# A change to a kernel

A Trainium2 kernel in raw Bass for eight cores. Each change is traced through the code before it is run; then its result is given, and at the end why.

## The inputs

From the reference program:

~~~python
kernel_name = 'mk_dlrm_tower_d1_rec_r8_9814b5'
~~~

The reference program's inputs, by name, type and shape, before any split over the cores:

~~~text
dense_ctx: float32 [2048, 16]
ids: int32 [2048, 40]
tbl_0: float32 [12500, 32]
tbl_1: float32 [1250, 32]
tbl_2: float32 [1000, 32]
tbl_3: float32 [12500, 32]
tbl_4: float32 [125000, 32]
tbl_5: float32 [125000, 32]
tbl_6: float32 [1000, 32]
tbl_7: float32 [125000, 32]
tbl_8: float32 [1250, 32]
tbl_9: float32 [1000, 32]
tbl_10: float32 [12500, 32]
tbl_11: float32 [1250, 32]
tbl_12: float32 [125000, 32]
tbl_13: float32 [12500, 32]
tbl_14: float32 [1250, 32]
tbl_15: float32 [1000, 32]
tbl_16: float32 [12500, 32]
tbl_17: float32 [12500, 32]
tbl_18: float32 [125000, 32]
tbl_19: float32 [12500, 32]
tbl_20: float32 [125000, 32]
tbl_21: float32 [1000, 32]
tbl_22: float32 [1000, 32]
tbl_23: float32 [1000, 32]
tbl_24: float32 [12500, 32]
tbl_25: float32 [12500, 32]
tbl_26: float32 [12500, 32]
tbl_27: float32 [1250, 32]
tbl_28: float32 [1000, 32]
tbl_29: float32 [1000, 32]
tbl_30: float32 [1000, 32]
tbl_31: float32 [12500, 32]
tbl_32: float32 [1000, 32]
tbl_33: float32 [1250, 32]
tbl_34: float32 [12500, 32]
tbl_35: float32 [1000, 32]
tbl_36: float32 [1000, 32]
tbl_37: float32 [1250, 32]
tbl_38: float32 [1000, 32]
tbl_39: float32 [12500, 32]
W_top1: float32 [796, 512]
b_top1: float32 [512]
W_top2: float32 [512, 256]
b_top2: float32 [256]
W_top3: float32 [256, 1]
L0_rec_W: float32 [780, 32, 32]
~~~

## The kernel

This version passes the check below. Lines that stand in the diff are not repeated here, as marked.

~~~python
from contextlib import ExitStack
import numpy as np
import concourse.bass as bass
from concourse import mybir
from concourse.alu_op_type import AluOpType as ALU
F32 = mybir.dt.float32
I32 = mybir.dt.int32
ACT = mybir.ActivationFunctionType
CORES = 8
P = 128
FIELDS = 40
DIM = 32
PER = P // DIM
GROUPS = FIELDS // PER
BATCH = 2048
ROWS = BATCH // CORES
BT = ROWS // P
DENSE = 16
H1, H2 = 512, 256
M1, M2 = H1 // P, H2 // P
KIND = "HHGHGHGGGG"
HOT_AT = [n for n in range(GROUPS) if KIND[n] == "H"]
COLD_AT = [n for n in range(GROUPS) if KIND[n] == "G"]
HOT_GROUPS = len(HOT_AT)
SMALL = (2, 6, 9, 15, 21, 22, 23, 28, 29, 30, 32, 35, 36, 38, 1, 8, 11, 14, 27, 33)[:PER * HOT_GROUPS]
SMALL_ROWS = (1000,) * 14 + (1250,) * 6
HOT = len(SMALL)
GROUP_ROWS = [max(SMALL_ROWS[PER * g:PER * (g + 1)]) for g in range(HOT_GROUPS)]
LOW_BITS = [3 if rows <= 8 * P else 4 for rows in GROUP_ROWS]
LOW = [1 << bits for bits in LOW_BITS]
HIGH = [-(-rows // low) for rows, low in zip(GROUP_ROWS, LOW)]
PARTS = [low * DIM // P for low in LOW]
TABLE_COLS = [PER * low * DIM for low in LOW]
TABLE_AT = [sum(TABLE_COLS[:g]) for g in range(HOT_GROUPS + 1)]
COLD = tuple(f for f in range(FIELDS) if f not in SMALL)
ORDER = [0] * FIELDS
for _i, _n in enumerate(HOT_AT):
    ORDER[PER * _n:PER * (_n + 1)] = SMALL[PER * _i:PER * (_i + 1)]
for _i, _n in enumerate(COLD_AT):
    ORDER[PER * _n:PER * (_n + 1)] = COLD[PER * _i:PER * (_i + 1)]
DIAGONAL = (((0, (1, 2)), (2, (3,)), (3, (0,))), ((1, (2, 3)),))
TILES = 4
def all_units():
    halves = [(n, h) for n in range(GROUPS) for h in range(n)]
    at = [[] for _ in range(GROUPS)]
    waiting = []
    for n in range(GROUPS):
        waiting += [(m, h) for m, h in halves if m == n]
        while len(waiting) > 1:
            two = sorted((waiting.pop(0), waiting.pop(0)), key=lambda x: x[1])
            at[n] += [("quad", two, 0), ("quad", two, 1)]
        if n % 2:
            at[n].append(("diagonal", n - 1))
    for half in waiting:
        at[GROUPS - 1].append(("half", half))
    return at
UNITS_AT = all_units()
UNIT_LIST = [u for us in UNITS_AT for u in us]
UNITS = len(UNIT_LIST)
# ... lines 60 to 66 stand in the diff
    if u >= LAST:
        return ZBLOCKS - 1, DIM * j + PER * (u - LAST)
    r = u % TWO_BLOCKS
    return 2 * (u // TWO_BLOCKS) + j % 2, DIM * (2 * (r % 2) + j // 2) + PER * (r // 2)
FIRST_COL = []
_cols = 0
for _u in UNIT_LIST:
    if _u[0] == "quad":
        FIRST_COL.append(_cols if _u[2] == 0 else FIRST_COL[-1])
        _cols += 2 * P if _u[2] == 1 else 0
    else:
# ... lines 78 to 84 stand in the diff
    unit, out = UNIT_LIST[u], []
    for j in range(TILES):
        i, k = divmod(j, 2)
        if unit[0] == "quad":
            n, h = unit[1][k]
            q = 2 * unit[2] + i
            out.append((FIRST_COL[u] + P * k, [(q, PER * n + q, h, range(PER))]))
        elif unit[0] == "half":
            n, h = unit[1]
            out.append((FIRST_COL[u] + P * j, [(j, PER * n + j, h, range(PER))]))
        else:
            n = unit[1] + i
            out.append((FIRST_COL[u] + P * j, [(q, PER * n + q, n, places) for q, places in DIAGONAL[k]]))
    return out
def last_group(u):
    unit = UNIT_LIST[u]
    if unit[0] == "quad":
        return max(n for n, _ in unit[1])
    return unit[1][0] if unit[0] == "half" else unit[1] + 1
PIECE_ENDS = []
for _p in range(PIECES):
    _want = W_COLS * (_p + 1) // PIECES
    PIECE_ENDS.append(min((end_col(u) for u in range(UNITS) if end_col(u) >= _want), default=W_COLS))
PIECE_ENDS[-1] = W_COLS
PIECE_OF = [min(p for p in range(PIECES) if PIECE_ENDS[p] >= end_col(u)) for u in range(UNITS)]
T_RING = 3
# ... lines 111 to 116 stand in the diff
    products = []
    waiting = []
    layer1 = []
    def slot(*what):
        slots.append(what)
        if what[0] in ("hot", "unit"):
            products.append(what)
        return len(slots) - 1
    def drain_two():
        u = waiting.pop(0)
        waiting.pop(0)
        order.append(("drain_units", u))
        if (u + 2) % TWO_BLOCKS == 0 or u + 2 == UNITS:
            blocks = sorted({z_place(u, j)[0] for j in range(TILES)})
            order.append(("zout", blocks))
            layer1.extend([("rest",)] + [("layer1", k, m) for k in blocks for m in range(M1) if m not in LATE])
    def piece_of_layer1():
        if layer1:
            order.append(layer1.pop(0))
    unit = 0
    for n in range(GROUPS):
        if KIND[n] == "H":
            g = HOT_AT.index(n)
            while len(waiting) > 1:
                drain_two()
            order += [("fill_hot", slot("hot", g, 0)), ("fill_hot", slot("hot", g, 1))]
            s = slot("turn", n)
            for part in range(PARTS[g]):
                order.append(("drain_hot", s, g, part))
                if part + 2 < PARTS[g]:
                    order.append(("fill_hot", slot("hot", g, part + 2)))
            order.append(("out", s, n))
# ... lines 149 to 154 stand in the diff
            continue
        ready = [u for m in range(n + 1) for u in range(UNITS) if u >= unit and UNIT_LIST[u] in UNITS_AT[m]]
        while ready:
            if UNIT_LIST[ready[0]][0] == "quad":
                two = [ready.pop(0), ready.pop(0)]
                order.append(("fill_two", [slot("unit", u) for u in two], two))
            else:
                two = [ready.pop(0)]
                order.append(("fill_one", slot("unit", two[0]), two[0]))
            unit += len(two)
            while len(waiting) > 1:
                drain_two()
            piece_of_layer1()
            piece_of_layer1()
# ... lines 169 to 178 stand in the diff
ORDERED, SLOTS, PRODUCTS = steps()
PRODUCT_OF = {what: i for i, what in enumerate(PRODUCTS)}
PRODUCT_SLOT = [SLOTS.index(what) for what in PRODUCTS]
DRAINS = [x for x in ORDERED if x[0] in ("drain_hot", "drain_units")]
DRAIN_OF = {}
for _i, _x in enumerate(DRAINS):
    if _x[0] == "drain_hot":
        DRAIN_OF[PRODUCT_OF["hot", _x[2], _x[3]]] = _i
    else:
        DRAIN_OF[PRODUCT_OF["unit", _x[1]]] = DRAIN_OF[PRODUCT_OF["unit", _x[1] + 1]] = _i
DRAIN_OF_UNITS = {x[1]: i for i, x in enumerate(DRAINS) if x[0] == "drain_units"}
DRAIN_NUMBER = {x[1:]: i for i, x in enumerate(DRAINS)}
# ... lines 191 to 198 stand in the diff
        def ps(name, shape):
            return ctx.enter_context(nc.psum_tensor(name, shape, F32))
# ... lines 201 to 208 stand in the diff
        table = sb("table", [P, TABLE_AT[-1]])
        gathered = sb("gathered", [P, len(COLD_AT), BT, P])
        emb = sb("emb", [P, GROUPS, ROWS])
# ... lines 212 to 219 stand in the diff
        h2 = sb("h2", [P, M2, ROWS])
        y = sb("y_sb", [1, ROWS])
        blank = sb("blank", [P, ROWS])
        blank2 = sb("blank2", [P, 1])
        ident = consts_sb[:, IDENT:IDENT + P]
        sel = consts_sb[:, SEL:SEL + SELS * DIM].rearrange("p (r m) -> p r m", r=SELS)
        fold = consts_sb[:, FOLD:FOLD + DIM]
        row_number = consts_sb[:, ROW:ROW + 1]
        low_number = consts_sb[:, LOWS:LOWS + max(PARTS)]
        b1_sb = consts_sb[:, B1:B1 + M1]
        b2_sb = consts_sb[:, B2:B2 + M2]
        w3_sb = consts_sb[:, W3:W3 + M2]
        t_ps = ps("t_ps", [P, T_RING, TILES, ROWS])
        h1_ps = ps("h1_ps", [P, M1 - len(LATE), ROWS])
        z_ps = ps("z_ps", [P, 2, ROWS])
        idx_loaded = sem("idx_loaded")
        hot_loaded = [sem(f"hot_loaded{g}") for g in range(HOT_GROUPS)]
        consts_loaded = sem("consts_loaded")
        table_loaded = [sem(f"table_loaded{g}") for g in range(HOT_GROUPS)]
        dense_loaded = sem("dense_loaded")
        w_loaded = [sem(f"w_loaded{p}") for p in range(PIECES)]
        w1_loaded = sem("w1_loaded")
        w2_loaded = sem("w2_loaded")
        gather_done = [sem(f"gather_done{i}") for i in range(len(COLD_AT))]
        blank_ready = sem("blank_ready")
        low_ready = sem("low_ready")
        high_ready = sem("high_ready")
        hot_ready = sem("hot_ready")
        t_ready = sem("t_ready")
        p_ready = sem("p_ready")
        drained = sem("drained")
# ... lines 251 to 257 stand in the diff
        y_ready = sem("y_ready")
        y_copied = sem("y_copied")
        y_stored = sem("y_stored")
        block = ctx.enter_context(nc.Block())
        @block.sync
# ... lines 263 to 272 stand in the diff
            def load_weights(p):
                first = PIECE_ENDS[p - 1] if p else 0
                sp.dma_start(w_sb[:, first:PIECE_ENDS[p]], weights[:, first:PIECE_ENDS[p]]).then_inc(w_loaded[p], 16)
            sp.dma_start(idx[:, :, :], ids).then_inc(idx_loaded, 16)
# ... lines 277 to 291 stand in the diff
            for i, n in enumerate(COLD_AT):
                for q in range(PER):
                    k = PER * n + q
                    for t in range(BT):
                        nc.gpsimd.indirect_dma_start(
                            gathered[:, i, t, DIM * q:DIM * (q + 1)], None, tables[ORDER[k]],
                            bass.IndirectOffsetOnAxis(ap=idx[:, t, k:k + 1], axis=0),
                        ).then_inc(gather_done[i], 16)
        @block.tensor
        def _(pe):
            def warm():
                pe.wait_ge(blank_ready, 1)
                for _ in range(WARM):
                    nc.tensor.matmul(z_ps[:, 0, :], blank[:, 0:P], blank[:, :], start=True, stop=True)
            def slot_free(s):
                if s < T_RING:
                    return
# ... lines 309 to 314 stand in the diff
                _, g, part = SLOTS[s]
                slot_free(s)
                if part == 0:
                    pe.wait_ge(table_loaded[g], 16)
                    pe.wait_ge(hot_ready, g + 1)
                for q in range(PER):
                    col = TABLE_AT[g] + LOW[g] * DIM * q + P * part
                    last = nc.tensor.matmul(t_ps[:, s % T_RING, q, :], table[0:HIGH[g], col:col + P],
                                            one_hots[0:HIGH[g], g % 2, q, :], start=True, stop=True)
                last.then_inc(t_ready, 1)
            def drain_hot(s, g, part):
# ... lines 326 to 331 stand in the diff
                    last = nc.tensor.matmul(t_ps[DIM * q:DIM * (q + 1), s % T_RING, 0, :], fold,
                                            prod[:, i % PROD_RING, q, :], start=(part == 0), stop=(part == PARTS[g] - 1))
                last.then_inc(drained, 1)
# ... lines 335 to 341 stand in the diff
                last.then_inc(turned, 1)
            def tile(s, u, j):
                col, fields = tile_pairs(u)[j]
                q, f = fields[0][:2]
# ... lines 346 to 362 stand in the diff
                tile(s[1], u[1], 0)
                tile(s[1], u[1], 2)
                tile(s[0], u[0], 1)
                tile(s[0], u[0], 3).then_inc(t_ready, 1)
                tile(s[1], u[1], 1)
# ... lines 368 to 374 stand in the diff
                if u < LAST:
                    r = u % TWO_BLOCKS // 2
                    for c in range(4):
                        last = nc.tensor.matmul(z_ps[DIM * c:DIM * (c + 1), :, :], sel[:, r, :],
                                                prod[:, i[c // 2] % PROD_RING, 2 * (c % 2):2 * (c % 2) + 2, :],
                                                start=(r == 0), stop=(r == SELS - 1))
                else:
                    for r in range(2):
# ... lines 383 to 417 stand in the diff
                    last = nc.tensor.matmul(t_ps[0:1, s3 % T_RING, 0, :], w3_sb[:, k:k + 1], h2[:, k, :],
                                            start=(k == 0), stop=(k == M2 - 1))
                last.then_inc(y_ready, 1)
            for step, *a in ORDERED:
                if step == "warm":
                    warm()
                elif step == "fill_hot":
                    fill_hot(*a)
                elif step == "drain_hot":
                    drain_hot(*a)
                elif step == "turn":
                    turn(*a)
                elif step == "fill_one":
                    fill_one(*a)
                elif step == "fill_two":
                    fill_two(*a)
                elif step == "drain_units":
# ... lines 435 to 440 stand in the diff
                    layers23(*a)
# ... lines 442 to 468 stand in the diff
            nc.scalar.activation(blank2[:, :], blank[:, 0:1], ACT.Relu)
            act.wait_ge(consts_loaded, 16)
            for step, *a in ORDERED:
                if step == "out":
# ... lines 473 to 515 stand in the diff
                                 (prod[:, i % PROD_RING, :, :], t_ps[:, s % T_RING, :, :]))
                if unit[0] == "quad":
                    h, g = (x[1] for x in unit[1])
                    second = emb[:, h:g + 1:max(g - h, 1), :].unsqueeze(1)
                elif unit[0] == "half":
# ... lines 521 to 528 stand in the diff
                    one_hot(*a)
                elif step == "fill_hot":
                    product(PRODUCT_OF[SLOTS[a[0]]])
                elif step == "fill_one":
                    product(PRODUCT_OF[SLOTS[a[0]]])
# ... lines 534 to 539 stand in the diff
ROW = FOLD + DIM
LOWS = ROW + 1
B1 = LOWS + max(PARTS)
B2 = B1 + M1
W3 = B2 + M2
CONSTS = W3 + M2 + 3
def pair_number(i, j):
    return i * FIELDS - i * (i + 1) // 2 + (j - i - 1)
def pair_of(first, second):
    return pair_number(min(first, second), max(first, second)), first > second
def build(shapes):
    nc = bass.Bass("TRN2", target_bir_lowering=False)
# ... lines 552 to 558 stand in the diff
    from concourse.bass_utils import run_bass_kernel_spmd
    a = {k: np.asarray(v) for k, v in inputs.items()}
    pairs = a["L0_rec_W"]
    turned = pairs.transpose(0, 2, 1)
    weights = np.zeros((PER, DIM, W_COLS // DIM, DIM), np.float32)
    w1 = np.zeros((P, ZBLOCKS, H1), np.float32)
    for u in range(UNITS):
        for j, (col, fields) in enumerate(tile_pairs(u)):
            block, row = z_place(u, j)
            for q, field, h, places in fields:
                for p in places:
# ... lines 570 to 578 stand in the diff
        for p in range(PER):
            consts[DIM * p:DIM * (p + 1), SEL + DIM * r + PER * r + p] = 1.0
    consts[np.arange(P), FOLD + np.arange(P) % DIM] = 1.0
    consts[:, ROW] = np.arange(P)
    for part in range(max(PARTS)):
        consts[:, LOWS + part] = P // DIM * part + np.arange(P) // DIM
    consts[:, B1:B1 + M1] = a["b_top1"].reshape(M1, P).T
    consts[:, B2:B2 + M2] = a["b_top2"].reshape(M2, P).T
    consts[:, W3:W3 + M2] = a["W_top3"].reshape(M2, P).T
    hot_tables = np.zeros((P, TABLE_AT[-1]), np.float32)
    for i, f in enumerate(SMALL):
        g, q = divmod(i, PER)
        rows = np.zeros((HIGH[g] * LOW[g], DIM), np.float32)
        rows[:SMALL_ROWS[i]] = a[f"tbl_{f}"]
        col = TABLE_AT[g] + LOW[g] * DIM * q
        hot_tables[:HIGH[g], col:col + LOW[g] * DIM] = rows.reshape(HIGH[g], LOW[g] * DIM)
# ... lines 595 to 601 stand in the diff
    }
    for f in COLD:
        shared[f"tbl_{f}"] = np.ascontiguousarray(a[f"tbl_{f}"])
    ids = a["ids"][:, list(ORDER)].reshape(CORES, BT, P, FIELDS).transpose(0, 2, 1, 3)
# ... lines 606 to 613 stand in the diff
    return np.concatenate([r.results[c]["y"].reshape(ROWS, 1) for c in range(CORES)])
~~~

## The check

Each version is built for the chip and then run in the instruction-level simulator with its race detector on. The run must end, and the outputs must be finite and agree with the reference within bounds. A version can fail by a data race, a semaphore race, a deadlock, NaN or inf, wrong values, a read of memory that it has not written, or a refusal by the build. The simulator fills memory that was never written with NaN and refuses most reads of bytes that still belong to an earlier tile. The race detector takes semaphore waits and drains, with what follows from them, as order. Queue order serves between TensorE's matmuls and transposes, except in the row-tile case below; on another engine it does not order a compute instruction's write after an earlier compute instruction's read, whatever the distance. It also counts as data races, when nothing orders them, two engines on one PSUM bank and 32-partition quadrant, reads included; two matmuls from different row tiles of one tiling mode into one bank and quadrant; and two Pool instructions in which different Q7 cores both read or both write the same 16 partitions, the cores being counted from each operand's start partition. A wait on an engine's compute instruction covers its earlier compute instructions. Most reads of SBUF or PSUM bytes last written under another tensor's name are refused, padding included.

## Change 1, to the kernel above

~~~diff
--- before.py
+++ after.py
@@ -60,7 +60,6 @@
 TWO_BLOCKS = 2 * P // (TILES * PER)
 LAST = UNITS // TWO_BLOCKS * TWO_BLOCKS
 ZBLOCKS = 2 * (UNITS // TWO_BLOCKS) + 1
-ZDENSE = (UNITS - LAST) * PER
 SELS = P // (4 * PER)
 assert UNITS - LAST == 2
 def z_place(u, j):
@@ -78,7 +77,7 @@
         FIRST_COL.append(_cols)
         _cols += TILES * P
 W_COLS = _cols
-PIECES = 5
+PIECES = 3
 def end_col(u):
     return FIRST_COL[u] + (2 if UNIT_LIST[u][0] == "quad" else TILES) * P
 def tile_pairs(u):
@@ -111,6 +110,8 @@
 PROD_RING = 6
 WARM = 8
 LATE = (2, 3)
+MIDDLE = 4
+LAYER2_ORDER = (0, 2, 1, 3)
 def steps():
     order = [("warm",), ("one_hot", 0), ("one_hot", 1)]
     slots = []
@@ -149,6 +150,8 @@
             if g + 2 < HOT_GROUPS:
                 order.append(("one_hot", g + 2))
         else:
+            if n == GROUPS - 1:
+                order.append(("middle", slot("middle")))
             s = slot("turn", n)
             order += [("turn", s, n), ("out", s, n)]
         if n + 1 < GROUPS and KIND[n + 1] == "H" and n < 1:
@@ -169,10 +172,13 @@
             waiting.extend(two)
     while len(waiting) > 1:
         drain_two()
-    order += [x for x in layer1 if x != ("rest",)]
-    late = slot("layer1")
+    last_ones = [x for x in layer1 if x != ("rest",)]
+    early = [x for x in last_ones if x[1] < ZBLOCKS - 1]
+    order[-2:-2] = early
+    order += last_ones[len(early):]
+    late = slot("late")
     before_last = next(i for i, x in enumerate(order) if x == ("zout", [ZBLOCKS - 1])) - 1
-    order[before_last:before_last] = [("late_layer1", late, k, m) for k in range(ZBLOCKS - 1) for m in LATE]
+    order[before_last:before_last] = [("late_layer1", late, k, m) for k in range(MIDDLE, ZBLOCKS - 1) for m in LATE]
     order += [("late_layer1", late, ZBLOCKS - 1, m) for m in LATE]
     order.append(("layers23", slot("layer2"), slot("layer3")))
     return order, slots, products
@@ -191,8 +197,9 @@
 ZOUTS = [x[1] for x in ORDERED if x[0] == "zout"]
 ZOUT_OF = {k: i for i, ks in enumerate(ZOUTS) for k in ks}
 assert [x[2] for x in ORDERED if x[0] == "out"] == list(range(GROUPS))
-assert [x for x in ORDERED if x[0] in ("drain_hot", "drain_units")] == DRAINS
-def tower(nc, ids, hot_ids, consts, hot_tables, dense_t, place, tables, weights, w1, w2, out):
+FIRST_OF_GROUP = [u for u in range(UNITS) if last_group(u) > max([last_group(v) for v in range(u)], default=-1)]
+FIRST_OF_PIECE = [u for u in range(UNITS) if PIECE_OF[u] not in [PIECE_OF[v] for v in range(u)]]
+def tower(nc, ids, hot_ids, consts, hot_tables, dense_w, tables, weights, w1, w2, out):
     with ExitStack() as ctx:
         def sb(name, shape, dt=F32):
             return ctx.enter_context(nc.sbuf_tensor(name, shape, dt))
@@ -201,8 +208,7 @@
         def sem(name):
             return ctx.enter_context(nc.semaphore(name))
         idx = sb("idx", [P, BT, FIELDS], I32)
-        hot_idx = sb("hot_idx", [P, 2, PER * ROWS], I32)
-        low = sb("low", [P, 2, PER * ROWS], I32)
+        low = sb("low", [P, HOT_GROUPS, PER * ROWS], I32)
         high = sb("high", [P, PER * ROWS], I32)
         one_hots = sb("one_hots", [P, 2, PER, ROWS])
         consts_sb = sb("consts_sb", [P, CONSTS])
@@ -212,8 +218,9 @@
         w_sb = sb("w_sb", [P, W_COLS])
         prod = sb("prod", [P, PROD_RING, TILES, ROWS])
         z = sb("z", [P, ZBLOCKS, ROWS])
-        dense = sb("dense", [DENSE, ROWS])
-        place_sb = sb("place_sb", [DENSE, DIM])
+        dense_sb = sb("dense_sb", [DENSE, ROWS + H1])
+        dense, w1_dense = dense_sb[:, 0:ROWS], dense_sb[:, ROWS:]
+        middle_sb = sb("middle_sb", [P, len(LATE), ROWS])
         w1_sb = sb("w1_sb", [P, ZBLOCKS, H1])
         w2_sb = sb("w2_sb", [P, M1, H2])
         h1 = sb("h1", [P, M1, ROWS])
@@ -251,7 +258,11 @@
         turned = sem("turned")
         emb_ready = sem("emb_ready")
         z_out = sem("z_out")
+        middle_ready = sem("middle_ready")
+        middle_out = sem("middle_out")
         h1_ready = sem("h1_ready")
+        late_ready = sem("late_ready")
+        b1_ready = sem("b1_ready")
         a1_ready = sem("a1_ready")
         h2_ready = sem("h2_ready")
         a2_ready = sem("a2_ready")
@@ -263,10 +274,7 @@
         def _(sp):
             def load_hot(g):
                 own = slice(TABLE_AT[g], TABLE_AT[g + 1])
-                if g >= 2:
-                    sp.wait_ge(low_ready, g - 1)
-                    sp.wait_ge(high_ready, g - 1)
-                sp.dma_start(hot_idx[:, g % 2, :], hot_ids[g:g + 1, :].broadcast_to([P, PER * ROWS])).then_inc(hot_loaded[g], 16)
+                sp.dma_start(low[:, g, :], hot_ids[g:g + 1, :].broadcast_to([P, PER * ROWS])).then_inc(hot_loaded[g], 16)
                 if g == 0:
                     sp.dma_start(consts_sb[:, :], consts).then_inc(consts_loaded, 16)
                 sp.dma_start(table[0:HIGH[g], own], hot_tables[0:HIGH[g], own]).then_inc(table_loaded[g], 16)
@@ -277,15 +285,13 @@
             load_hot(0)
             load_hot(1)
             load_weights(0)
-            for p in range(1, PIECES):
-                if p + 1 < HOT_GROUPS:
-                    load_hot(p + 1)
-                load_weights(p)
-                if p == 2:
-                    sp.dma_start(w1_sb[:, :, :], w1).then_inc(w1_loaded, 16)
+            for g in range(2, HOT_GROUPS):
+                load_hot(g)
+            load_weights(1)
+            sp.dma_start(dense_sb[:, :], dense_w).then_inc(dense_loaded, 16)
+            sp.dma_start(w1_sb[:, :, :], w1).then_inc(w1_loaded, 16)
+            load_weights(2)
             sp.dma_start(w2_sb[:, :, :], w2).then_inc(w2_loaded, 16)
-            sp.dma_start(dense[:, :], dense_t).then_inc(dense_loaded, 16)
-            sp.dma_start(place_sb[:, :], place).then_inc(dense_loaded, 16)
         @block.gpsimd
         def _(pool):
             pool.wait_ge(idx_loaded, 16)
@@ -309,6 +315,8 @@
                 what = SLOTS[s - T_RING]
                 if what[0] == "turn":
                     pe.wait_ge(emb_ready, what[1] + 1)
+                elif what[0] == "middle":
+                    pe.wait_ge(middle_out, 1)
                 else:
                     pe.wait_ge(p_ready, PRODUCT_OF[what] + 1)
             def fill_hot(s):
@@ -326,6 +334,7 @@
                 i = PRODUCT_OF["hot", g, part]
                 if part == 0:
                     slot_free(s)
+                if (g, part) == (0, 0):
                     pe.wait_ge(consts_loaded, 16)
                 pe.wait_ge(p_ready, i + 1)
                 for q in range(PER):
@@ -335,7 +344,6 @@
             def turn(s, n):
                 i = COLD_AT.index(n)
                 slot_free(s)
-                pe.wait_ge(consts_loaded, 16)
                 pe.wait_ge(gather_done[i], 16 * PER * BT)
                 for t in range(BT):
                     last = nc.tensor.transpose(t_ps[:, s % T_RING, 0, P * t:P * (t + 1)], gathered[:, i, t, :], ident)
@@ -346,17 +354,22 @@
                 rows = slice(DIM * q, DIM * (q + 1)) if UNIT_LIST[u][0] == "quad" else slice(0, P)
                 return nc.tensor.matmul(t_ps[:, s % T_RING, j, :], w_sb[rows, col:col + P],
                                         emb[rows, f // PER, :], start=True, stop=True)
+            def unit_ready(u):
+                if u in FIRST_OF_PIECE:
+                    pe.wait_ge(w_loaded[PIECE_OF[u]], 16)
+                if u in FIRST_OF_GROUP:
+                    pe.wait_ge(emb_ready, last_group(u) + 1)
             def fill_one(s, u):
-                pe.wait_ge(w_loaded[PIECE_OF[u]], 16)
-                pe.wait_ge(emb_ready, last_group(u) + 1)
+                unit_ready(u)
                 slot_free(s)
                 for j in range(TILES):
                     last = tile(s, u, j)
                 last.then_inc(t_ready, 1)
             def fill_two(s, u):
-                pe.wait_ge(w_loaded[PIECE_OF[u[1]]], 16)
-                pe.wait_ge(emb_ready, last_group(u[1]) + 1)
-                slot_free(s[0])
+                unit_ready(u[0])
+                unit_ready(u[1])
+                if s[0] >= T_RING and not SLOTS[s[0] - T_RING][0] == SLOTS[s[1] - T_RING][0] == "unit":
+                    slot_free(s[0])
                 slot_free(s[1])
                 tile(s[0], u[0], 0)
                 tile(s[0], u[0], 2)
@@ -368,7 +381,6 @@
                 tile(s[1], u[1], 3).then_inc(t_ready, 1)
             def drain_units(u):
                 i = PRODUCT_OF["unit", u], PRODUCT_OF["unit", u + 1]
-                pe.wait_ge(consts_loaded, 16)
                 if u % TWO_BLOCKS == 0 and u:
                     pe.wait_ge(z_out, u // TWO_BLOCKS)
                 pe.wait_ge(p_ready, i[1] + 1)
@@ -383,35 +395,54 @@
                         for j in range(TILES):
                             last = nc.tensor.matmul(z_ps[DIM * j:DIM * (j + 1), 0, :], sel[:, r, :],
                                                     prod[:, i[r] % PROD_RING, j, :], start=(r == 0), stop=(r == 1))
-                            if r == 0 and j == 0:
-                                pe.wait_ge(dense_loaded, 32)
-                                nc.tensor.matmul(z_ps[0:DIM, 0, :], place_sb[:, :], dense[:, :], start=False, stop=False)
                 last.then_inc(drained, 1)
             def layer1(k, m):
                 if m == 0:
+                    pe.wait_ge(z_out, ZOUT_OF[k] + 1)
+                if (k, m) == (0, 0):
                     pe.wait_ge(w1_loaded, 16)
-                    pe.wait_ge(z_out, ZOUT_OF[k] + 1)
+                    pe.wait_ge(dense_loaded, 16)
+                    for i in range(M1 - len(LATE)):
+                        nc.tensor.matmul(h1_ps[:, i, :], w1_dense[:, P * i:P * (i + 1)], dense,
+                                         start=(i == 0), stop=False, skip_group_check=True)
                 last = nc.tensor.matmul(h1_ps[:, m, :], w1_sb[:, k, P * m:P * (m + 1)], z[:, k, :],
-                                        start=(k == 0 and m == 0), stop=(k == ZBLOCKS - 1), skip_group_check=True)
+                                        start=False, stop=(k == ZBLOCKS - 1), skip_group_check=True)
                 if k == ZBLOCKS - 1 and m == M1 - len(LATE) - 1:
                     last.then_inc(h1_ready, 1)
+            def middle(s):
+                slot_free(s)
+                for i, m in enumerate(LATE):
+                    nc.tensor.matmul(t_ps[:, s % T_RING, i, :], w1_dense[:, P * m:P * (m + 1)], dense,
+                                     start=(i == 0), stop=False, skip_group_check=True)
+                for k in range(MIDDLE):
+                    for i, m in enumerate(LATE):
+                        last = nc.tensor.matmul(t_ps[:, s % T_RING, i, :], w1_sb[:, k, P * m:P * (m + 1)], z[:, k, :],
+                                                start=False, stop=(k == MIDDLE - 1), skip_group_check=True)
+                last.then_inc(middle_ready, 1)
             def late_layer1(s, k, m):
-                if (k, m) == (0, LATE[0]):
+                i = LATE.index(m)
+                if (k, i) == (MIDDLE, 0):
                     slot_free(s)
-                last = nc.tensor.matmul(t_ps[:, s % T_RING, m - LATE[0], :], w1_sb[:, k, P * m:P * (m + 1)], z[:, k, :],
-                                        start=(k == 0 and m == LATE[0]), stop=(k == ZBLOCKS - 1), skip_group_check=True)
-                if (k, m) == (ZBLOCKS - 1, M1 - 1):
-                    last.then_inc(h1_ready, 1)
+                    for j in range(len(LATE)):
+                        nc.tensor.matmul(t_ps[:, s % T_RING, j, :], ident, middle_sb[:, j, :],
+                                         start=(j == 0), stop=False, skip_group_check=True)
+                last = nc.tensor.matmul(t_ps[:, s % T_RING, i, :], w1_sb[:, k, P * m:P * (m + 1)], z[:, k, :],
+                                        start=False, stop=(k == ZBLOCKS - 1), skip_group_check=True)
+                if (k, m) == (ZBLOCKS - 1, LATE[-1]):
+                    last.then_inc(late_ready, 1)
             def layers23(s2, s3):
                 pe.wait_ge(w2_loaded, 16)
                 slot_free(s2)
                 slot_free(s3)
-                for k in range(M1):
-                    pe.wait_ge(a1_ready, k + 1)
+                for k in LAYER2_ORDER:
+                    if k in LATE:
+                        pe.wait_ge(b1_ready, LATE.index(k) + 1)
+                    else:
+                        pe.wait_ge(a1_ready, k + 1)
                     for m in range(M2):
                         last = nc.tensor.matmul(t_ps[:, s2 % T_RING, 2 * m, :], w2_sb[:, k, P * m:P * (m + 1)], h1[:, k, :],
-                                                start=(k == 0), stop=(k == M1 - 1))
-                        if k == M1 - 1:
+                                                start=(k == LAYER2_ORDER[0]), stop=(k == LAYER2_ORDER[-1]))
+                        if k == LAYER2_ORDER[-1]:
                             last.then_inc(h2_ready, 1)
                 for k in range(M2):
                     pe.wait_ge(a2_ready, k + 1)
@@ -435,6 +466,8 @@
                     drain_units(*a)
                 elif step == "layer1":
                     layer1(*a)
+                elif step == "middle":
+                    middle(*a)
                 elif step == "late_layer1":
                     late_layer1(*a)
                 elif step == "layers23":
@@ -442,27 +475,35 @@
         @block.scalar
         def _(act):
             def emb_out(s, n):
+                done = nc.scalar.copy(emb[:, n, :], t_ps[:, s % T_RING, 0, :])
                 if KIND[n] == "H":
-                    act.wait_ge(drained, DRAIN_NUMBER[s, HOT_AT.index(n), PARTS[HOT_AT.index(n)] - 1] + 1)
+                    done._wait_ge(drained, DRAIN_NUMBER[s, HOT_AT.index(n), PARTS[HOT_AT.index(n)] - 1] + 1)
                 else:
-                    act.wait_ge(turned, COLD_AT.index(n) + 1)
-                nc.scalar.copy(emb[:, n, :], t_ps[:, s % T_RING, 0, :]).then_inc(emb_ready, 1)
+                    done._wait_ge(turned, COLD_AT.index(n) + 1)
+                done.then_inc(emb_ready, 1)
             def zout(blocks):
                 u = TWO_BLOCKS * (blocks[0] // 2 + 1) - 2 if len(blocks) == 2 else LAST
-                act.wait_ge(drained, DRAIN_OF_UNITS[u] + 1)
                 n = len(blocks)
-                nc.scalar.copy(z[:, blocks[0]:blocks[0] + n, :], z_ps[:, 0:n, :]).then_inc(z_out, 1)
-            def layers123(late, s2, s3):
-                for m in range(M1):
-                    act.wait_ge(h1_ready, m // 2 + 1)
-                    source = t_ps[:, late % T_RING, m - LATE[0], :] if m in LATE else h1_ps[:, m, :]
-                    nc.scalar.activation(h1[:, m, :], source, ACT.Relu, bias=b1_sb[:, m:m + 1]).then_inc(a1_ready, 1)
+                done = nc.scalar.copy(z[:, blocks[0]:blocks[0] + n, :], z_ps[:, 0:n, :])
+                done._wait_ge(drained, DRAIN_OF_UNITS[u] + 1)
+                done.then_inc(z_out, 1)
+            def middle(s):
+                done = nc.scalar.copy(middle_sb[:, :, :], t_ps[:, s % T_RING, 0:len(LATE), :])
+                done._wait_ge(middle_ready, 1)
+                done.then_inc(middle_out, 1)
+            def layers123(s2, s3):
+                for m in range(M1 - len(LATE)):
+                    done = nc.scalar.activation(h1[:, m, :], h1_ps[:, m, :], ACT.Relu, bias=b1_sb[:, m:m + 1])
+                    done._wait_ge(h1_ready, 1)
+                    done.then_inc(a1_ready, 1)
                 for m in range(M2):
-                    act.wait_ge(h2_ready, m + 1)
-                    nc.scalar.activation(h2[:, m, :], t_ps[:, s2 % T_RING, 2 * m, :], ACT.Relu,
-                                         bias=b2_sb[:, m:m + 1]).then_inc(a2_ready, 1)
-                act.wait_ge(y_ready, 1)
-                nc.scalar.copy(y[0:1, :], t_ps[0:1, s3 % T_RING, 0, :]).then_inc(y_copied, 1)
+                    done = nc.scalar.activation(h2[:, m, :], t_ps[:, s2 % T_RING, 2 * m, :], ACT.Relu,
+                                                bias=b2_sb[:, m:m + 1])
+                    done._wait_ge(h2_ready, m + 1)
+                    done.then_inc(a2_ready, 1)
+                done = nc.scalar.copy(y[0:1, :], t_ps[0:1, s3 % T_RING, 0, :])
+                done._wait_ge(y_ready, 1)
+                done.then_inc(y_copied, 1)
                 act.wait_ge(y_copied, 1)
                 act.dma_start(out, y[0:1, :]).then_inc(y_stored, 16)
             act.wait_ge(blank_ready, 1)
@@ -473,43 +514,43 @@
                     emb_out(*a)
                 elif step == "zout":
                     zout(*a)
+                elif step == "middle":
+                    middle(*a)
                 elif step == "layers23":
-                    layers123(SLOTS.index(("layer1",)), *a)
+                    layers123(*a)
             act.wait_ge(y_stored, 16)
         @block.vector
         def _(dve):
             def one_hot(g):
-                dve.wait_ge(hot_loaded[g], 16)
                 if g >= 1:
                     dve.wait_ge(hot_ready, g)
-                nc.vector.tensor_scalar(high[:, :], hot_idx[:, g % 2, :], LOW_BITS[g], None,
+                dve.wait_ge(hot_loaded[g], 16)
+                nc.vector.tensor_scalar(high[:, :], low[:, g, :], LOW_BITS[g], None,
                                         ALU.logical_shift_right).then_inc(high_ready, 1)
-                if g >= 2:
-                    dve.wait_ge(p_ready, PRODUCT_OF["hot", g - 2, PARTS[g - 2] - 1] + 1)
-                nc.vector.tensor_scalar(low[:, g % 2, :], hot_idx[:, g % 2, :], LOW[g] - 1, None,
+                dve.wait_ge(high_ready, g + 1)
+                nc.vector.tensor_scalar(low[:, g, :], low[:, g, :], LOW[g] - 1, None,
                                         ALU.bitwise_and).then_inc(low_ready, 1)
                 if g == 0:
                     dve.wait_ge(consts_loaded, 16)
                 if g >= 2:
                     dve.wait_ge(t_ready, PRODUCT_OF["hot", g - 2, PARTS[g - 2] - 1] + 1)
-                dve.wait_ge(high_ready, g + 1)
                 nc.vector.tensor_scalar(one_hots[0:HIGH[g], g % 2, :, :].rearrange("p q b -> p (q b)"),
                                         high[0:HIGH[g], :], row_number[0:HIGH[g]], None, ALU.is_equal).then_inc(hot_ready, 1)
             def product(i):
                 what, s = PRODUCTS[i], PRODUCT_SLOT[i]
-                dve.wait_ge(t_ready, i + 1)
-                if i >= PROD_RING:
-                    dve.wait_ge(drained, DRAIN_OF[i - PROD_RING] + 1)
                 if what[0] == "hot":
-                    product_hot(i, s, *what[1:])
+                    done = product_hot(i, s, *what[1:])
                 else:
-                    product_unit(i, s, what[1])
+                    done = product_unit(i, s, what[1])
+                done._wait_ge(t_ready, i + 1)
+                done.then_inc(p_ready, 1)
             def product_hot(i, s, g, part):
-                dve.wait_ge(low_ready, g + 1)
-                nc.vector.scalar_tensor_tensor(prod[:, i % PROD_RING, :, :].rearrange("p q b -> p (q b)"), low[:, g % 2, :],
-                                               low_number[:, part:part + 1],
-                                               t_ps[:, s % T_RING, :, :].rearrange("p q b -> p (q b)"),
-                                               ALU.is_equal, ALU.mult).then_inc(p_ready, 1)
+                if part == 0:
+                    dve.wait_ge(low_ready, g + 1)
+                return nc.vector.scalar_tensor_tensor(prod[:, i % PROD_RING, :, :].rearrange("p q b -> p (q b)"), low[:, g, :],
+                                                      low_number[:, part:part + 1],
+                                                      t_ps[:, s % T_RING, :, :].rearrange("p q b -> p (q b)"),
+                                                      ALU.is_equal, ALU.mult)
             def product_unit(i, s, u):
                 unit = UNIT_LIST[u]
                 result, first = (x.rearrange("p (i k) b -> p i k b", i=2) for x in
@@ -521,8 +562,13 @@
                     second = emb[:, unit[1][1]:unit[1][1] + 1, :].unsqueeze(1)
                 else:
                     second = emb[:, unit[1]:unit[1] + 2, :].unsqueeze(2)
-                dve.wait_ge(emb_ready, last_group(u) + 1)
-                nc.vector.tensor_tensor(result, first, second.broadcast_to([P, 2, 2, ROWS]), ALU.mult).then_inc(p_ready, 1)
+                return nc.vector.tensor_tensor(result, first, second.broadcast_to([P, 2, 2, ROWS]), ALU.mult)
+            def layer1_out(s):
+                for i, m in enumerate(LATE):
+                    done = nc.vector.tensor_scalar(h1[:, m, :], t_ps[:, s % T_RING, i, :], b1_sb[:, m:m + 1], 0.0,
+                                                   ALU.add, ALU.max)
+                    done._wait_ge(late_ready, 1)
+                    done.then_inc(b1_ready, 1)
             nc.vector.memset(blank[:, :], 0.0).then_inc(blank_ready, 1)
             for step, *a in ORDERED:
                 if step == "one_hot":
@@ -534,6 +580,8 @@
                 elif step == "fill_two":
                     for s in a[0]:
                         product(PRODUCT_OF[SLOTS[s]])
+                elif step == "layers23":
+                    layer1_out(SLOTS.index(("late",)))
 IDENT = 0
 SEL = IDENT + P
 FOLD = SEL + SELS * DIM
@@ -552,7 +600,7 @@
     aps = {k: nc.dram_tensor(k, shape, mybir.dt.from_np(dtype), kind="ExternalInput").ap()
            for k, (shape, dtype) in shapes.items()}
     out = nc.dram_tensor("y", (1, ROWS), F32, kind="ExternalOutput").ap()
-    tower(nc, aps["ids"], aps["hot_ids"], aps["consts"], aps["hot_tables"], aps["dense_t"], aps["place"],
+    tower(nc, aps["ids"], aps["hot_ids"], aps["consts"], aps["hot_tables"], aps["dense_w"],
           {f: aps[f"tbl_{f}"] for f in COLD}, aps["weights"], aps["w1"], aps["w2"], out)
     return nc
 def kernel(**inputs):
@@ -570,9 +618,6 @@
                     k, is_turned = pair_of(ORDER[field], ORDER[PER * h + p])
                     weights[q, :, col // DIM + p, :] = turned[k] if is_turned else pairs[k]
                     w1[row + p, block] = a["W_top1"][k]
-    w1[ZDENSE:ZDENSE + DENSE, ZBLOCKS - 1] = a["W_top1"][-DENSE:]
-    place = np.zeros((DENSE, DIM), np.float32)
-    place[np.arange(DENSE), ZDENSE + np.arange(DENSE)] = 1.0
     consts = np.zeros((P, CONSTS), np.float32)
     consts[np.arange(P), IDENT + np.arange(P)] = 1.0
     for r in range(SELS):
@@ -595,7 +640,6 @@
     shared = {
         "weights": weights.reshape(P, W_COLS),
         "w1": w1,
-        "place": place,
         "consts": consts,
         "hot_tables": hot_tables,
         "w2": np.ascontiguousarray(a["W_top2"].reshape(M1, P, H2).transpose(1, 0, 2)),
@@ -606,8 +650,9 @@
     hot_ids = a["ids"][:, list(SMALL)].reshape(CORES, ROWS, HOT_GROUPS, PER).transpose(0, 2, 3, 1)
     hot_ids = hot_ids.reshape(CORES, HOT_GROUPS, PER * ROWS)
     dense_t = a["dense_ctx"].reshape(CORES, ROWS, DENSE).transpose(0, 2, 1)
+    dense_w = [np.concatenate([dense_t[c], a["W_top1"][-DENSE:]], axis=1) for c in range(CORES)]
     maps = [{**shared, "ids": np.ascontiguousarray(ids[c]), "hot_ids": np.ascontiguousarray(hot_ids[c]),
-             "dense_t": np.ascontiguousarray(dense_t[c])}
+             "dense_w": np.ascontiguousarray(dense_w[c])}
             for c in range(CORES)]
     nc = build({k: (v.shape, v.dtype) for k, v in maps[0].items()})
     r = run_bass_kernel_spmd(nc, maps, core_ids=list(range(CORES)))
~~~

### Trace

**Step 1, the diff in order.**
- Constants: ZDENSE goes, PIECES 5→3, MIDDLE = 4 and LAYER2_ORDER appear.
- steps(): a ("middle", slot) step before turn 9. The remaining layer1 steps are placed before the last drain. late_layer1 covers blocks 4 and 5, then 6.
- The DRAINS assert goes; FIRST_OF_GROUP and FIRST_OF_PIECE appear.
- SBUF: hot_idx goes, low has four groups, dense_sb holds dense and w1_dense, middle_sb is new.
- Semaphores: middle_ready, middle_out, late_ready and b1_ready are new.
- SP: the loads are reordered without waits.
- PE: slot_free knows "middle". Waits in drain_hot, turn, the fills and drain_units are thinned. Dense goes into layer 1 directly. middle and late_layer1 use t_ps slots. Layer 2 runs 0, 2, 1, 3.
- ACT: waits move onto instructions; middle copy added; layers123 handles only m = 0, 1.
- DVE: in-place low; product loses its `drained` and `emb_ready` waits; layer1_out is added.
- Host: dense_w replaces dense_t and place.

**Step 2, the numbers.** HOT_AT is 0, 1, 3, 5 and COLD_AT is 2, 4, 6, 7, 8, 9. PARTS are 2, 2, 2, 4. There are 45 halves, so 44 quad units, one half and five diagonals: UNITS = 50. TWO_BLOCKS = 16, LAST = 48, ZBLOCKS = 7. Units filled through groups 1 to 9 total 1, 3, 8, 12, 17, 23, 32, 40, 50.

**Step 3, memory.** low grows from 8 to 16 KiB while hot_idx gives 8 KiB back. dense_sb takes 3072 B and middle_sb 2048 B. The growth is under 4 KiB, and w_sb (34816), prod (24576), table (20480) and the rest come to about 162 KiB in all, against about 208 KiB. PSUM is unchanged: six banks for t_ps, one for h1_ps, one for z_ps. Space is no problem.

**Step 4, the hot indices.** Can a DMA into low[:, g] meet a reader? Each g has its own columns and one load. `dve.wait_ge(hot_loaded[g], 16)` precedes the shift, and `dve.wait_ge(high_ready, g + 1)` precedes the in-place AND. The next write of high waits for `hot_ready, g`. product_hot waits low_ready at part 0, and later parts follow on the same engine. These accesses are ordered.

**Step 5, middle.** Does PE read z blocks 0 to 3 before they exist? middle() itself has no z_out wait. Before n = 9, 40 units are filled and at most three remain waiting, so drain_units(32) is already in PE order, and its `pe.wait_ge(z_out, u // TWO_BLOCKS)` asks for 2. That covers blocks 0 to 3. layer1(0, 0) waits w1_loaded and dense_loaded and comes earlier too. The slot before middle in its ring place is unit 37, awaited through p_ready. Unit 41 reuses middle's place: SLOTS[s-3] for (40, 41) are unit 39 and middle, so both slot_free calls run and the second waits middle_out. Closed.

**Step 6, the PSUM groups.** In middle and late, the two outputs are 256 fp32 each, one bank together. The first matmul has start, the second finds its bits clear and overwrites, and later ones accumulate. That matches the Trainium skill's PSUM page: start clears the bits of the whole bank, and one start on the first matmul serves disjoint columns. The same holds for h1_ps. The reseed through ident and middle_sb goes through PE, after middle_out, which unit 41 awaited.

**Step 7, the tail.** The last two entries before `order[-2:-2] = early` are drain_units 48 and zout [6], since fill_one 48 and 49 leave [48, 49] waiting. late_layer1 for k = 4, 5 follows layer1(4, 0), which waits z_out 3. late_layer1 for k = 6 follows layer1(6, 0), which waits z_out 4. The late, layer2 and layer3 slots reuse those of units 47, 48, 49. No loop of waits shows here.

**Step 8, thinned emb and slot waits.** product_unit lost `emb_ready`; PE waits for it at the first unit of each new highest group, and t_ready carries that on. fill_two skips slot_free(s[0]) only when both former users are units, where s[1]'s p_ready count is the larger. Both hold.

**Step 9, the prod ring.** The removed lines were `if i >= PROD_RING: dve.wait_ge(drained, DRAIN_OF[i - PROD_RING] + 1)`. Is product i-6 drained before the fill of product i in PE order, so that t_ready covers it? By hand:
- n = 0: hot products 0, 1. n = 1: hot products 2, 3, then fill_one unit 0 = product 4; waiting [0].
- n = 2: fill_two units 1, 2 = products 5, 6. waiting had one entry, so nothing drains; it becomes [0, 1, 2].
- n = 3 (H): drain_two takes 0, 1; waiting [2]. Hot parts of g = 2 are products 7, 8.
- Units 3, 4 = products 9, 10. Waiting [2] drains nothing, then [2, 3, 4].
- Units 5, 6 = products 11, 12. `order.append(("fill_two", ...))` comes first, and only then does `while len(waiting) > 1: drain_two()` append drain_units(2).

Product 12 writes prod[:, 0], since 12 % 6 = 0. Product 6, which is unit 2, sits in the same place. drain_units(2) reads `prod[:, i[c // 2] % PROD_RING, ...]` with i = (6, 9), and stands in PE order after the matmul whose t_ready is the 13th.

**Step 10, does anything else order them?** Product 12 carries only `done._wait_ge(t_ready, i + 1)`, that is 13. product_unit has no other wait. The DVE instructions before it, products 9 to 11, wait for t_ready values of earlier fills. The latest one_hot step's waits (hot_ready, hot_loaded, high_ready, t_ready of an early hot product) concern earlier work. DVE's write and PE's read of prod[:, 0] are therefore unordered; a late PE could even read unit 6's product as unit 2's. The old wait on drained closed exactly this.

**Step 11, other ring positions.** In a steady run of fills, at most three units are undrained, so i-6 is covered. The hole opens where hot products sit between a waiting unit and later fills. At n = 5 four hot parts can do the same.

**Step 12, weighing.** Operand rules and order elsewhere hold on the printed lines. The unordered write of product 12 against the matmuls of drain_units(2) exists on every schedule and comes early. No deadlock or refusal is seen before it. The forecast is a data race on prod between VectorE and TensorE.

Verdict before the run: it fails with a data race (chance of passing: 5 in 100).

### Result

The version failed with a data race.

~~~text
RaceCondition: Single-core race (core 0)
WRITE(prod) without proper synchronization with prior op READ(prod) which is PE instruction #91, but this WRITE is only synchronized with PE instructions through #90.
Prior Instruction I-288 :  PE Matmult out=[dt.float32@z_ps_set:[[512, 32], [1, 512]]] in=[dt.float32@prod_set:[[6144, 128], [1, 512]], dt.float32@consts_sb_set+160:[[432, 128], [1, 32]]] start_tensor_calc=False stop_tensor_calc=False tile_size=(128, 32) tile_position=(0, 0) 
Current Instruction I-825 : DVE TensorTensor wait:S[t_ready]>=13 out=[dt.float32@prod_set:[[6144, 128], [1, 1024]]] in=[dt.float32@t_ps_set+1024:[[3072, 128], [1, 1024]], dt.float32@emb_set+256:[[2560, 128], [0, 2], [1, 512]]] op=AluOpType.mult  update:S[p_ready]++1
~~~

## Trying a fix

Steps 9 and 10 found this fault. The write waiting `S[t_ready]>=13` is product 12. PE #91 is the first matmul of `drain_units(2)`, reading unit 2's product in the same ring place; #90 ends the fill. The repair must restore the `drained` wait that `product` lost.

~~~diff
--- before.py
+++ after.py
@@ -539,4 +539,6 @@
             def product(i):
                 what, s = PRODUCTS[i], PRODUCT_SLOT[i]
+                if i >= PROD_RING:
+                    dve.wait_ge(drained, DRAIN_OF[i - PROD_RING] + 1)
                 if what[0] == "hot":
                     done = product_hot(i, s, *what[1:])
~~~

Every write of a reused prod place now follows the last matmul that read it, at the positions around n = 5 too. The risk is a loop of waits: `drain_units(2)` needs only p_ready 10, so product 12 can wait for it, and of the products the later drains likewise need only those before the waiting one. The new middle step waits for unit 37, whose ring wait concerns an earlier drain. Memory does not grow. A hidden second fault in the large change remains the main doubt. Chance of passing: 88 in 100.

The patched version passed the check.

The pass confirms that the restored wait closes the race on `prod`, and the check finds no second fault; the patched version was not run on a chip. The patch cures the fault. Elsewhere in the ring the earlier drain already precedes the fill in TensorE order, the positions around n = 5 included, so there the wait repeats an order that `t_ready` carries. It gives up the change's removal of that wait. The try's "must restore" is too strict: the code also admits the same wait on product 12 alone, or a `drain_two()` placed before the fill of units 5 and 6, which would put `drain_units(2)` ahead of that fill in TensorE order. Neither was run.

## Why change 1 failed

The rule, from the check, is that semaphore waits and drains, with what follows from them, order two engines. Before the change, the wait on `drained` in `product` gave that order on each reuse of a ring place. The Trainium skill's overview calls unsynchronised access to the same memory by independent engines a real hazard, so a chip could sum unit 6's product as unit 2's (not run).

The trace in hindsight. The forecast was right, by the real cause. Step 9 decided it, and step 10 holds too: nothing else ordered the two accesses.

Step 11 is false in "At n = 5 four hot parts can do the same": after group 4, units 10 and 11 are the only ones waiting, and `drain_two()` takes both before the hot fills, so nothing waits. Products 18 to 21 replace 12 to 15, all drained in earlier PE order.

Step 1 is too broad in "The remaining layer1 steps are placed before the last drain": only those for blocks below 6 are, and block 6's are appended after its zout, as step 7 assumes. The patched version, which keeps the rest of the change, settles the doubts about middle, the late groups and the other thinned waits for the simulator.

To carry over. When a ring's reuse wait is removed because another engine's queue order should imply it, list fills and drains in that queue's real order, including where other products enter between a waiting item and its drain, and test every index against index minus ring size.
